# A change to a kernel

A Trainium2 kernel in raw Bass for eight cores. Each change is traced through the code before it is run; then its result is given, and at the end why.

## The inputs

The reference program's inputs, by name, type and shape, before any split over the cores:

~~~text
L0_attn_hidden_states: float32 [8, 2048, 1024]
L0_attn_Wq: float32 [256, 1024]
L0_attn_Wk: float32 [256, 1024]
L0_attn_Wv: float32 [1024, 1024]
L0_attn_Wo: float32 [1024, 1024]
L0_attn_g_weight: float32 [64]
L0_ffn_W1: float32 [4096, 1024]
L0_ffn_b1: float32 [4096]
L0_ffn_W2: float32 [1024, 4096]
L0_ffn_b2: float32 [1024]
~~~

## The kernel

This version passes the check below. Parts that the changes do not touch are left out, as marked.

~~~python
import contextlib
import math
import numpy as np
import concourse.bass as bass
import concourse.mybir as mybir
from concourse.bass_utils import run_bass_kernel_spmd
F32 = mybir.dt.float32
BF16 = mybir.dt.bfloat16
AF = mybir.ActivationFunctionType
ALU = mybir.AluOpType
AX = mybir.AxisListType.X
T = 2048
D = 1024
E = 64
FF = 4096
NT = 16
KD = 8
NI = 32
NJ = 32
SC = 1.0 / math.sqrt(32.0)
BI = 4.0 / math.sqrt(32.0)
KB = 1024
SBUF_BASE = 16512
EMPTIED_BY = {"q": "D", "k": "D", "qk": "D", "qg": "A", "qv": "AD", "s": "A",
              "vk": "AD", "v": "A", "kx": "A", "q2": "A", "vv": "A", "v1": "A", "t": "A",
              "wo": "D", "th": "D"}
TH_SLOT = 26
def ln_tile(i):
    return {0: 5, 1: 6, 2: 8, 3: 9}.get(i, i + 7 if i <= 8 else None)
LN_LATE = {0: 4, 2: 7, 4: 10}
def turned_first(i):
    t = ln_tile(i - 1) if i else None
    return () if t is None else (t,)
def turned_late(i):
    return (LN_LATE[i],) if i in LN_LATE else ()
def own_unit(n):
    if 16 <= n < 28:
        return ("kx", n)
    return ("v", n) if n % 16 == 15 else ("vk", n)
def side_unit(i):
    B, ph = i // 4, i % 4
    if i < 16:
        base = 16 + 4 * (B - 1)
        if B == 0:
            return (None, None, ("qk", 1), ("qg", 1))[ph]
        return (("vv", base), ("qk", B + 1), ("qv", B + 1), ("v1", base + 3))[ph]
    elif B < 7 and ph in (1, 2):
        return (("qk", "qg")[ph - 1], B + 1)
    return None
def side_value(B):
    return 16 + 4 * (B - 2) + 2
def value_unit(n):
    if not 16 <= n < 28:
        return own_unit(n)
    m, r = divmod(n - 16, 4)
    return (("vv", n), ("vv", n - 1), ("qv", m + 2), ("v1", n))[r]
def square_unit(B):
    return ("qv" if 2 <= B <= 4 else "qg", B)
N_FIRST = 17
N_SETUP = 26
def unit_table():
    order = [("q", 0), ("k", 0), ("qg", 0)]
    for i in range(NI):
        order += [("s", i)]
        if i == 0:
            order += [("vk", 0)]
        order += [("t", t) for t in turned_first(i)]
        if i + 1 < NI:
            order += [own_unit(i + 1)]
            if (i + 1) % 16:
                order += [("q2", i + 1)]
        order += [("t", t) for t in turned_late(i)]
        if i >= 19:
            order += [("wo", i - 3)]
        if side_unit(i) is not None:
            order += [side_unit(i)]
        if i == TH_SLOT:
            order += [("th", 0)]
    return order + [("wo", 29), ("wo", 30), ("wo", 31)]
UNITS = unit_table()
UID = {u: n for n, u in enumerate(UNITS)}
A_DONE = []
D_DONE = []
for _kind, _n in UNITS:
    A_DONE.append((A_DONE[-1] if A_DONE else 0) + ("A" in EMPTIED_BY[_kind]))
    D_DONE.append((D_DONE[-1] if D_DONE else 0) + ("D" in EMPTIED_BY[_kind]))
PAIR_NO = [(n - UID[("s", 31)]) % 2 for n in range(len(UNITS))]
assert PAIR_NO[UID[("wo", 28)]] == 1
PAIR_NO[UID[("wo", 29)]] = 1
PAIR_NO[UID[("wo", 30)]] = 2
PAIR_NO[UID[("wo", 31)]] = 1
LAST_ON_PAIR = [max([m for m in range(n) if PAIR_NO[m] == PAIR_NO[n]], default=None)
                for n in range(len(UNITS))]
LOADS = [("a1", n) for n in range(16)] + [("t1", n) for n in range(12)]
LOADS += [("t2", 0), ("t1", 12), ("t2", 1), ("t1", 13), ("t2", 2), ("t1", 14),
          ("t2", 3), ("t1", 15)]
LOADS += [("t2", n) for n in range(4, 16)]
LID = {x: n for n, x in enumerate(LOADS)}
STG = [n % 2 for n in range(28)] + [None] * (len(LOADS) - 28)
for _n in range(12, 16):
    STG[LID[("t1", _n)]] = _n % 2
for _n in range(16):
    STG[LID[("t2", _n)]] = (3, 2, 3, 2, 0, 1, 0, 1, 4, 5, 0, 1, 4, 5, 0, 1)[_n]
ORD = [STG[:n + 1].count(STG[n]) for n in range(len(LOADS))]
GP_Q = {3: 1, 6: 2, 10: 3, 14: 4, 18: 5, 22: 6, 26: 7}
GP_LOADS = {8: [0, 1], 25: [16], 26: [17], 30: [18]}
# ... lines 107 to 110 left out
T_PE = 4
# ... lines 112 to 114 left out
def updates(i):
    return i + 1 if i < 15 else i
NU = 16
NG = 2 * NU
PRODUCTS = ("P1", "P7", "P5", "P6", "P2", "P4", "P3")
def up_order():
    order = []
    for g in range(NG):
        for name in PRODUCTS:
            if name not in ("P7", "P4"):
                order.append((g, name))
            elif g >= 2:
                order.append((g - 1, name))
        if g == 0:
            order += [(0, "P7"), (0, "P4")]
    return order + [(NG - 1, "P7"), (NG - 1, "P4")]
UP_NO = {x: n + 1 for n, x in enumerate(up_order())}
DOWN_NO = {}
# ... lines 133 to 138 left out
OUT = []
# ... lines 140 to 145 left out
def out_no(q, name):
    return 4 * q + [x[0] for x in OUT[4 * q:4 * q + 4]].index(name)
LAST_OF = {"C11": "P2", "C22": "P7", "C12": "P3", "C21": "P4"}
ROW_SUM_AT = {21: "T1", 23: "T2", 25: "T4", 27: "T3"}
SIGN_AT = {20: 0, 22: 1, 24: 2, 26: 3, 28: 4, 29: 5, 30: 6, 31: 7}
def build_program():
    nc = bass.Bass("TRN2", target_bir_lowering=False)
    x_d = nc.dram_tensor("x", [T, D], F32, kind="ExternalInput").ap()
    wqk_d = nc.dram_tensor("wqk", [2, 128, KD, 256], F32, kind="ExternalInput").ap()
    wv_d = nc.dram_tensor("wv", [2, KD, 128, 512], F32, kind="ExternalInput").ap()
    wo_d = nc.dram_tensor("wo", [KD, 2, 128, 512], F32, kind="ExternalInput").ap()
    g_d = nc.dram_tensor("g128", [128, 1], F32, kind="ExternalInput").ap()
    w1_d = nc.dram_tensor("w1r", [16, 4, 128, 512], F32, kind="ExternalInput").ap()
    b1_d = nc.dram_tensor("b1r", [128, 32], F32, kind="ExternalInput").ap()
    w2_d = nc.dram_tensor("w2r", [16, 4, 128, 512], F32, kind="ExternalInput").ap()
    b2_d = nc.dram_tensor("b2r", [1, D], F32, kind="ExternalInput").ap()
    out_d = nc.dram_tensor("out", [T, D], F32, kind="ExternalOutput").ap()
    res_scr = nc.dram_tensor("res_scr", [T, D], F32, kind="Internal").ap()
    h_scr = nc.dram_tensor("h_scr", [NJ, 128, 4, 256], BF16, kind="Internal").ap()
    def at(name, shape, dt, off_kb):
        return nc.alloc_sbuf_tensor_at(name, shape, dt,
                                       offset=SBUF_BASE + int(off_kb * KB))
# ... lines 168 to 194 left out
    du2 = at("du2", [128, 512], F32, 182)
    res = at("res", [128, 4, 512], F32, 36)
    xs = at("xs", [128, 2, 512], F32, 44)
    rst = at("rst", [128, 3, D], F32, 64)
    wqk = at("wqk_sb", [128, 2, KD, 256], BF16, 76)
    wv = at("wv_sb", [128, 2, KD, 512], BF16, 84)
    xr = at("xr", [128, 4, D], F32, 60)
    xn_tm = at("xn_tm", [128, 2, D], BF16, 200)
    ident = at("ident", [128, 128], BF16, 196.25)
    hio = at("hio", [128, 8], F32, 48.25)
    htmp = at("htmp", [128, 8], F32, 48.5)
    hmask = at("hmask", [128, 8], F32, 48.75)
    wo = at("wo_sb", [128, KD, D], BF16, 100)
    yT = at("yT", [128, NT, KD, 128], BF16, 116)
    qblk = at("qblk", [128, 2, 8, 512], BF16, 148)
    qkT = at("qkT", [128, 2, 2, 512], BF16, 164)
    vk = at("vk", [128, 2, 1024], BF16, 168)
    v2 = at("v2", [128, 12, 512], BF16, 48)
    kf0 = at("kf0", [128, 2, 8, 8, 16], BF16, 172)
    kf1 = at("kf1", [128, 2, 2, 128], BF16, 176)
    qf0 = at("qf0", [128, 2, 8, 128], BF16, 177)
    Am = at("Am", [128, 2, 8, 128], BF16, 181)
    qf1 = at("qf1", [128, 2, 2, 512], BF16, 185)
    st0 = at("st0", [128, 512], BF16, 189)
    st1 = at("st1", [128, 2, 256], BF16, 190)
    ysq = at("ysq", [128, 512], BF16, 191)
    ytm = at("ytm", [128, 2, 512], BF16, 192)
    L0 = at("L0", [128, 8, 8, 16], BF16, 194)
    L1 = at("L1", [128, 8, 8], BF16, 196)
    KX = at("KX", [128, 8, 64], BF16, 196.5)
    tril05 = at("tril05", [128, 128], BF16, 197.75)
    tio = at("tio", [128, 8, 16], F32, 198)
    Ix = at("Ix", [128, 8, 25], BF16, 198.5)
    Bh = at("Bh", [128, 8], F32, 199)
    mio = at("mio", [128, 2, 4], F32, 199.25)
    mtmp = at("mtmp", [128, 4], F32, 199.5)
    m1 = at("m1", [128, 2, 4], F32, 199.75)
    C_G, C_EPS, C_BI, C_Z, C_O, C_J = 0, 1, 2, 3, 4, 12
    C_S1, C_S2, C_TH, C_T1, C_T1N, C_T2, C_T2N = 5, 6, 7, 8, 9, 10, 11
    C_A1, C_A2 = 16, 32
    C_B1 = 48
    C_ST = 80
    C_MV = 104
    C_SD = 108
    C_RC = 110
    C_SS = 112
    C_SR = 128
    C_RI = 144
    C_ONES = 256
    def cc(col, n=1):
        return consts[:, col:col + n]
    nc.const_aps.register(F32, 0.0, cc(C_Z))
    nc.const_aps.register(F32, 1.0, cc(C_O))
    pSS = nc.alloc_psum_tensor("pSS", [128, 1024], F32)
    pST = nc.alloc_psum_tensor("pST", [128, 1024], F32)
    pY = nc.alloc_psum_tensor("pY", [128, 1024], F32)
    pW = nc.alloc_psum_tensor("pW", [128, 1024], F32)
    def set_of(g):
        return (pSS, pST) if g == 0 or g % 2 else (pW, pY)
    def set_before(g):
        return {0: None, 1: 0, 2: None}.get(g, g - 2)
    def up_bank(g, name):
        v, w = set_of(g)
        return {"C11": v[:, 0:512], "C12": v[:, 512:1024],
                "C21": w[:, 0:512], "C22": w[:, 512:1024]}[name]
    def down_bank(q, name):
        v, w = (pSS, pST) if q % 2 else (pW, pY)
        return {"C11": v[:, 0:512], "C12": v[:, 512:1024],
                "C21": w[:, 0:512], "C22": w[:, 512:1024]}[name]
    def h_part(q, u, par, half):
        return hP[u // 8][:, q % 4, 2 * (u % 8) + par, half, :]
    def h_parts(q, jh, par, half):
        return hP[jh][:, q % 4, par:16:2, half, :]
    def bank(key, half=0):
        t = (pSS, pW, pY)[PAIR_NO[UID[key]]]
        return t[:, 512 * half:512 * half + 512]
    def banks(key):
        return (pSS, pW, pY)[PAIR_NO[UID[key]]][:]
    ctx = contextlib.ExitStack()
    def S(name):
        return ctx.enter_context(nc.semaphore(name))
    class Ring:
        def __init__(self, name, k):
            self.s = [S(f"{name}{n}") for n in range(k)]
        def inc(self, dma, i):
            dma.then_inc(self.s[i % len(self.s)], 16)
        def wait_done(self, e, i):
            e.wait_ge(self.s[i % len(self.s)], 16 * (i // len(self.s) + 1))
    dC = S("dC"); dB2 = S("dB2"); dX = Ring("dX", 4); dA2 = Ring("dA2", 3)
    dQK = [S("dQK0"), S("dQK1")]; dV0 = [S("dV0a"), S("dV0b")]; dV1 = [S("dV1a"), S("dV1b")]; dWO = S("dWO")
    dQS = S("dQS"); dQP = S("dQP"); dQR = S("dQR"); dYT = Ring("dYT", 2); dXS = Ring("dXS", 2)
    dRS = Ring("dRS", 3); dRL = Ring("dRL", 4); dO = Ring("dO", 4)
    dL = [S(f"dL{n}") for n in range(6)]
    sIO = S("sIO"); gMK = S("gMK"); sMS = S("sMS"); sSU = S("sSU")
    sLB = S("sLB"); sLA = S("sLA"); sLS = S("sLS"); sLR = S("sLR"); sXN = S("sXN")
    pWU = S("pWU"); pYD = S("pYD"); pU = S("pU")
    pTH = S("pTH"); pT = S("pT"); pP = S("pP"); pD = S("pD"); pDU = S("pDU")
    aT = S("aT"); aW = S("aW"); aYS = S("aYS"); aRS = S("aRS"); aS0 = S("aS0")
    sA1 = S("sA1"); sA1D = S("sA1D"); sA2 = [S("sA2a"), S("sA2d")]; sSG = S("sSG"); sRW = S("sRW"); aG = S("aG")
    aSD = S("aSD"); aS5 = S("aS5"); aU2 = S("aU2")
    aDS = S("aDS"); aD5 = S("aD5"); aDU = S("aDU")
    dQM = S("dQM"); dW = S("dW"); dKF = S("dKF"); dRD = S("dRD"); dRC = S("dRC")
    dNM = S("dNM"); dS1 = S("dS1"); sTR = S("sTR"); sTH = S("sTH"); sTC = S("sTC")
    sWOG = S("sWOG"); sT1 = S("sT1"); sT2 = S("sT2"); sTA = S("sTA")
    dRB = S("dRB"); dRX = S("dRX"); dOE = S("dOE"); dRU = S("dRU")
    dC12 = S("dC12"); dC22 = S("dC22"); sTS = S("sTS")
    sWA = S("sWA"); sWS = S("sWS"); sTW = S("sTW"); sTWA = S("sTWA"); sHA = S("sHA")
    sH = {"S1": S("sH1"), "S2": S("sH2"), "S3": S("sH3"), "S4": S("sH4")}
    dHS = [S("dHS0"), S("dHS1")]; dHL = Ring("dHL", 8)
    def load_done(e, key):
        n = LID[key]
        e.wait_ge(dL[STG[n]], 16 * ORD[n])
    def unit_filled(e, key):
        e.wait_ge(pWU, UID[key] + 1)
    def unit_emptied(e, key):
        if "A" in EMPTIED_BY[key[0]]:
            e.wait_ge(aW, A_DONE[UID[key]])
        if "D" in EMPTIED_BY[key[0]]:
            e.wait_ge(dW, D_DONE[UID[key]])
    def bank_free(e, key):
        m = LAST_ON_PAIR[UID[key]]
        if m is not None:
            unit_emptied(e, UNITS[m])
    def q_ready(e, B):
        unit_emptied(e, ("qk" if B else "q", B))
    def k_ready(e, B):
        unit_emptied(e, ("qk" if B else "k", B))
    TURN = (pW, pSS, pST, pY)
    def product(e, g, name):
        e.wait_ge(pP, UP_NO[(g, name)])
    def down_product(e, q, name):
        e.wait_ge(pD, DOWN_NO[(q, name)])
    def evicted(e, q, name):
        e.wait_ge(dOE, out_no(q, name) + 1)
    def turned(e, t):
        if t < T_PE:
            e.wait_ge(aT, t + 1)
        else:
            unit_emptied(e, ("t", t))
    Q_SHARE = 4
    def values(n):
        return v2[:, n - 16, :] if 16 <= n < 28 else vk[:, n % 2, 0:512]
    def q_block(e, B, heads, done):
        q_ready(e, B)
        for h in heads:
            e.dma_start(out=qblk[16 * h:16 * h + 16, B % 2, h, :],
                        in_=qkT[16 * h:16 * h + 16, B % 2, 0, :]).then_inc(done, 16)
    def sync_stream(e):
        def x_in(t):
            dX.inc(e.dma_start(out=xr[:, t % 4, :],
                               in_=x_d[t * 128:(t + 1) * 128, :]), t)
        def x_next(t):
            e.wait_ge(sXN, t + 1)
            if t == 0:
                e.wait_ge(dQK[0], 16)
            elif t <= 2:
                e.wait_ge(dV0[t - 1], 16)
            if t + 4 < NT:
                x_in(t + 4)
# ... lines 354 to 357 left out
        def q_raw(B):
            q_ready(e, B)
            for g in range(2):
                e.dma_start(out=qf1[64:128, B % 2, g, :],
                            in_=qkT[64 * g:64 * g + 64, B % 2, 0, :]).then_inc(dQR, 16)
        def y_out(i):
            e.wait_ge(dNM, i + 1)
            if i >= 2:
                dYT.wait_done(e, i - 2)
            dYT.inc(e.dma_start(
                out=yT[:, i % 16, 4 * (i // 16):4 * (i // 16) + 4, :],
                in_=ytm[:, i % 2, :].rearrange("p (b i) -> p b i", b=4, i=128),
                transpose=True), i)
        def res_out(c):
            unit_emptied(e, ("wo", 16 + c))
            dRS.inc(e.dma_start(out=res_scr[c * 128:(c + 1) * 128, :],
                                in_=rst[:, c % 3, :]), c)
        for t in range(3):
            x_next(t)
        e.wait_ge(sMS, 4)
        q_raw(0)
        for t in (3, 4):
            x_next(t)
        for i in range(NI):
            if i >= 1:
                y_out(i - 1)
            if i and i in LN_LATE:
                x_next(LN_LATE[i])
            if ln_tile(i) is not None:
                x_next(ln_tile(i))
            if side_unit(i) is not None and side_unit(i)[0] == "qk":
                q_block(e, i // 4 + 1, range(8 - Q_SHARE), dQS)
                q_raw(i // 4 + 1)
# ... lines 391 to 395 left out
        def a2_in(n):
            if n >= 3:
                e.wait_ge(sA2[(n - 3) % 2], (n - 3) // 2 + 1)
            else:
                unit_filled(e, ("wo", 31))
            dA2.inc(e.dma_start(
                out=stg2[n % 3][:].rearrange("p (m f) -> p m f", m=4, f=512),
                in_=w2_d[n].rearrange("m p f -> p m f")), n)
        for n in range(16):
            a2_in(n)
        def res_in(n):
            name, t, dh = OUT[n]
            if n >= 4:
                dO.wait_done(e, n - 4)
            dRL.inc(e.dma_start(out=res[:, n % 4, :],
                                in_=res_scr[t * 128:(t + 1) * 128,
                                            dh * 512:(dh + 1) * 512]), n)
            if n >= 2:
                e.wait_ge(dRX, n - 1)
            dXS.inc(e.dma_start(out=xs[:, n % 2, :],
                                in_=x_d[t * 128:(t + 1) * 128,
                                        dh * 512:(dh + 1) * 512]), n)
# ... lines 418 to 424 left out
    def gp_stream(e):
        e.iota(tio[:].rearrange("p a b -> p (a b)"), [[1, 128]], base=0,
               channel_multiplier=-1,
               allow_small_or_imprecise_dtypes=True).then_inc(sIO, 1)
        e.iota(hio[:], [[-16, 8]], base=0, channel_multiplier=1,
               allow_small_or_imprecise_dtypes=True).then_inc(sIO, 1)
        e.iota(mio[:, 0, :], [[-8, 4]], base=0, channel_multiplier=1,
               allow_small_or_imprecise_dtypes=True).then_inc(sIO, 1)
        e.iota(mio[:, 1, :], [[-16, 4]], base=-64, channel_multiplier=1,
               allow_small_or_imprecise_dtypes=True).then_inc(sIO, 1)
        e.wait_ge(sSU, N_FIRST)
        e.memset(m1[:], 0.0).then_inc(sMS, 1)
        e.memset(kf1[:].rearrange("p a g t -> p (a g t)"), 1.0).then_inc(sMS, 1)
        e.memset(qf1[:].rearrange("p a g t -> p (a g t)"), 1.0).then_inc(sMS, 1)
        e.memset(qblk[:, 1, :, :].rearrange("p h t -> p (h t)").bitcast(F32),
                 0.0).then_inc(sMS, 1)
        for t in range(3):
            dX.wait_done(e, t)
# ... lines 443 to 445 left out
            e.dma_start(out=wv[:, 0, 4 * n:4 * n + 4, :],
                        in_=wv_d[0, 4 * n:4 * n + 4].rearrange("k p f -> p k f")
                        ).then_inc(dV0[n], 16)
        def wo_in(n):
            e.dma_start(
                out=wo[:, 2 * n:2 * n + 2, :].rearrange("p k (h f) -> p (k h) f",
                                                        h=2, f=512),
                in_=wo_d[2 * n:2 * n + 2].rearrange("k h p f -> p (k h) f")
            ).then_inc(dWO, 16)
        def load(n):
            kind, u = LOADS[n]
            before = [m for m in range(n) if STG[m] == STG[n]]
            if before:
                was, wu = LOADS[before[-1]]
                if was == "a1" and wu in A1_DVE:
                    e.wait_ge(sA1D, A1_DVE.index(wu) + 1)
                elif was == "a1":
                    e.wait_ge(sA1, A1_ACT.index(wu) + 1)
                else:
                    e.wait_ge({"t1": sT1, "t2": sT2}[was], wu + 1)
            if kind == "t2" and u < 2:
                e.wait_ge(sA2[1], 7 + u)
            if kind == "t2" and u in (8, 9):
                product(e, NG - 1, "P4")
            src = w1_d[u] if kind in ("a1", "t1") else w2_d[u]
            e.dma_start(out=stg[STG[n]][:].rearrange("p (m f) -> p m f", m=4, f=512),
                        in_=src.rearrange("m p f -> p m f")).then_inc(dL[STG[n]], 16)
        for i in range(NI):
            am = Am[:, i % 2, :, :]
            unit_emptied(e, ("s", i))
            e.affine_select(am, am, [[0, 8], [1, 128]], ALU.is_ge, 0.0, base=0,
                            channel_multiplier=-1).then_inc(gMK, 1)
            if i < 2:
                e.dma_start(out=wv[:, 1, 4 * i:4 * i + 4, :],
                            in_=wv_d[1, 4 * i:4 * i + 4].rearrange("k p f -> p k f")
                            ).then_inc(dV1[i], 16)
            if i in GP_Q:
                q_block(e, GP_Q[i], range(8 - Q_SHARE, 8), dQP)
            if i in (4, 5, 6, 10):
                wo_in({4: 0, 5: 1, 6: 2, 10: 3}[i])
            if i == 7:
                e.dma_start(out=wqk[:, 1, :, :], in_=wqk_d[1]).then_inc(dQK[1], 16)
            if i == 10:
                e.dma_start(out=b2bc[:], in_=b2_d.broadcast_to([128, D])).then_inc(dB2, 16)
            for n in GP_LOADS.get(i, []):
                load(n)
        for n in range(19, len(LOADS)):
            load(n)
        for par in range(2):
            e.wait_ge(dHS[par], 16 * NU)
        for q in range(4):
            down_product(e, q, "C22" if q < 2 else "P4")
            for jh in range(2):
                dHL.inc(e.dma_start(
                    out=hP[jh][:, q, :, :, :].rearrange("p j h t -> p j (h t)"),
                    in_=h_scr[16 * jh:16 * jh + 16, :, q, :].rearrange(
                        "j p x -> p j x")), 2 * q + jh)
    def vec_stream(e):
        su = [0]
        def pub(ins):
            su[0] += 1
            ins.then_inc(sSU, 1)
        def fence():
            e.wait_ge(sSU, su[0])
        def ln_a(t):
            dX.wait_done(e, t)
            s6 = C_ST + 12 * (t % 2)
            e.bn_stats(cc(s6, 6), xr[:, t % 4, 0:512]).then_inc(sLB, 1)
            e.bn_stats(cc(s6 + 6, 6), xr[:, t % 4, 512:1024]).then_inc(sLB, 1)
            e.wait_ge(sLB, 2 * t + 2)
            e.bn_aggr(cc(C_MV + 2 * (t % 2), 2), cc(s6, 12)).then_inc(sLA, 1)
        def ln_b(t):
            e.wait_ge(sLS, t + 1)
            e.reciprocal(cc(C_RC + t % 2), cc(C_SD + t % 2)).then_inc(sLR, 1)
            if t >= T_PE + 2:
                unit_filled(e, ("t", t - 2))
            elif t >= 2:
                e.wait_ge(pT, t - 1)
            e.wait_ge(sLR, t + 1)
            e.tensor_scalar(xn_tm[:, t % 2, :], xr[:, t % 4, :],
                            cc(C_MV + 2 * (t % 2)), cc(C_RC + t % 2),
                            ALU.subtract, ALU.mult).then_inc(sXN, 1)
        pub(e.memset(cc(C_EPS), 1e-5))
        pub(e.memset(cc(C_BI), BI))
        pub(e.memset(cc(C_Z), 0.0))
        pub(e.memset(cc(C_O), 1.0))
        pub(e.memset(consts[:, C_ONES:C_ONES + 128], 1.0))
        e.wait_ge(sIO, 2)
        t2 = tio[:].rearrange("p a b -> p (a b)")
        pub(e.tensor_single_scalar(ident[:], t2, 0.0, ALU.is_equal))
        pub(e.tensor_single_scalar(Ix[:, :, 0:16], tio[:], 0.0, ALU.is_equal))
        pub(e.tensor_single_scalar(Ix[:, :, 16:25], tio[:, :, 0:9], 0.0,
                                   ALU.is_equal))
        pub(e.tensor_single_scalar(htmp[:], hio[:], 0.0, ALU.is_ge))
        fence()
        pub(e.scalar_tensor_tensor(hmask[:], hio[:], 15.0, htmp[:], ALU.is_le,
                                   ALU.mult))
        pub(e.tensor_reduce(Bh[:], Ix[:, :, 0:16], AX, ALU.add))
        pub(e.tensor_copy(L0[:, :, 0, :], Ix[:, :, 0:16]))
        ixw = Ix[:, :, 1:17]
        window = bass.AP(ixw.tensor, ixw.offset,
                         [list(ixw.ap[0]), [25, 8], [1, 7], [1, 16]])
        pub(e.tensor_tensor(L0[:, :, 1:8, :],
                            Ix[:, :, 0:16].unsqueeze(2).broadcast_to([128, 8, 7, 16]),
                            window, ALU.add))
        pub(e.tensor_tensor(L1[:], Ix[:, :, 0:8], Ix[:, :, 8:16], ALU.add))
        pub(e.tensor_copy(KX[:, :, 0:24], Ix[:, :, 0:24]))
        pub(e.tensor_copy(KX[:, :, 24:48], Ix[:, :, 1:25]))
        fence()
        pub(e.scalar_tensor_tensor(KX[:, :, 48:64], Ix[:, :, 0:16], 2.0,
                                   Bh[:].unsqueeze(2).broadcast_to([128, 8, 16]),
                                   ALU.mult, ALU.subtract))
        assert su[0] == N_FIRST
        ln_a(0)
        ln_a(1)
        ln_b(0)
        ln_a(2)
        ln_b(1)
        ln_a(3)
        ln_b(2)
        ln_b(3)
        e.wait_ge(sIO, 4)
        e.wait_ge(sMS, 1)
        pub(e.tensor_scalar(mtmp[0:32], mio[0:32, 0, :], 0.0, 1.0 / 32, ALU.is_ge,
                            ALU.mult))
        pub(e.tensor_scalar(mtmp[32:64], mio[32:64, 0, :], 32.0, 1.0 / 32, ALU.is_ge,
                            ALU.mult))
        pub(e.tensor_scalar(mtmp[64:128], mio[64:128, 1, :], 0.0, 0.25, ALU.is_ge,
                            ALU.mult))
        fence()
        pub(e.scalar_tensor_tensor(m1[0:32, 0, :], mio[0:32, 0, :], 7.0, mtmp[0:32],
                                   ALU.is_le, ALU.mult))
        pub(e.scalar_tensor_tensor(m1[32:64, 1, :], mio[32:64, 0, :], 39.0,
                                   mtmp[32:64], ALU.is_le, ALU.mult))
        pub(e.scalar_tensor_tensor(
            m1[64:128, :, :], mio[64:128, 1, :].unsqueeze(1).broadcast_to([64, 2, 4]),
            15.0, mtmp[64:128].unsqueeze(1).broadcast_to([64, 2, 4]), ALU.is_le,
            ALU.mult))
        pub(e.memset(m1[32:33, 0, :], 1.0))
        pub(e.memset(m1[0:1, 1, :], 1.0))
        pub(e.tensor_scalar(tril05[:], t2, 0.0, 0.5, ALU.is_ge, ALU.mult))
        assert su[0] == N_SETUP
        def empty_first(kind, half):
            unit_filled(e, (kind, 0))
            e.tensor_copy(qkT[:, 0, half, :], bank((kind, 0))).then_inc(dW, 1)
        def empty_qk(B):
            unit_filled(e, ("qk", B))
            e.tensor_copy(qkT[:, B % 2, :, :].rearrange("p a t -> p (a t)"),
                          banks(("qk", B))).then_inc(dW, 1)
        def empty_kx(n):
            key = own_unit(n)
            if key[0] == "vk":
                unit_filled(e, key)
                e.tensor_copy(vk[:, n % 2, 512:1024], bank(key, 1)).then_inc(dW, 1)
        def empty_v(B):
            unit_filled(e, ("qv", B))
            e.tensor_copy(values(side_value(B)), bank(("qv", B), 1)).then_inc(dW, 1)
        def features_k(i):
            b = i % 2
            key = own_unit(i)
            if key[0] == "vk":
                e.wait_ge(dW, D_DONE[UID[key]])
            else:
                unit_emptied(e, key)
            kx = vk[:, b, 512:1024].rearrange("p (h f) -> p h f", h=8, f=64)
            k16 = kx[:, :, 0:16]
            p0 = list(k16.ap[0])
            e.tensor_tensor(kf0[:, b, :, 0, :], k16, kx[:, :, 48:64], ALU.mult)
            e.tensor_tensor(
                kf0[:, b, :, 2:8:2, :],
                bass.AP(k16.tensor, k16.offset, [p0, [64, 8], [0, 3], [1, 16]]),
                bass.AP(k16.tensor, k16.offset + 2, [p0, [64, 8], [2, 3], [1, 16]]),
                ALU.mult)
            e.tensor_tensor(
                kf0[:, b, :, 1:8:2, :],
                bass.AP(k16.tensor, k16.offset, [p0, [64, 8], [0, 4], [1, 16]]),
                bass.AP(k16.tensor, k16.offset + 24, [p0, [64, 8], [2, 4], [1, 16]]),
                ALU.mult)
            o1 = kf1[:, b, :, :]
            q1 = list(o1.ap[0])
            e.tensor_tensor(
                bass.AP(o1.tensor, o1.offset, [q1, [160, 2], [8, 4], [1, 8]]),
                bass.AP(k16.tensor, k16.offset, [p0, [256, 2], [64, 4], [1, 8]]),
                bass.AP(k16.tensor, k16.offset + 8, [p0, [256, 2], [64, 4], [1, 8]]),
                ALU.mult)
            e.tensor_copy(
                bass.AP(o1.tensor, o1.offset + 64, [q1, [128, 2], [16, 4], [1, 16]]),
                bass.AP(k16.tensor, k16.offset, [p0, [256, 2], [64, 4], [1, 16]])
            ).then_inc(dKF, 1)
        def rms_and_scale(i):
            b = i % 2
            e.wait_ge(aRS, i + 1)
            ri = cc(C_RI + 8 * b, 8)
            e.reciprocal(ri, cc(C_SR + 8 * b, 8)).then_inc(dRC, 1)
            if i >= 2:
                dYT.wait_done(e, i - 2)
            e.wait_ge(dRC, i + 1)
            e.tensor_tensor(
                ytm[:, b, :].rearrange("p (h f) -> p h f", h=8, f=E),
                pY[:, 512 * b:512 * b + 512].rearrange("p (h f) -> p h f", h=8, f=E),
                ri.unsqueeze(2).broadcast_to([128, 8, E]), ALU.mult).then_inc(dNM, 1)
        def square_sums(i):
            b = i % 2
            e.wait_ge(aYS, i + 1)
            e.tensor_reduce(cc(C_SS + 8 * b, 8),
                            ysq[:].rearrange("p (h f) -> p h f", h=8, f=E),
                            AX, ALU.add).then_inc(dRD, 1)
        def empty_wo(i):
            c = i - 16
            unit_filled(e, ("wo", i))
            if c >= 3:
                dRS.wait_done(e, c - 3)
            if c == 0:
                e.wait_ge(dB2, 16)
            e.tensor_tensor(rst[:, c % 3, :], banks(("wo", i)), b2bc[:],
                            ALU.add).then_inc(dW, 1)
        def abs_sum(key, col):
            load_done(e, key)
            e.tensor_reduce(cc(col), stg[STG[LID[key]]][:], AX, ALU.add,
                            apply_absolute_value=True).then_inc(sA1D, 1)
        def sum_part(i):
            if i in A1_SLOT and A1_SLOT.index(i) in A1_DVE:
                n = A1_SLOT.index(i)
                abs_sum(("a1", n), C_A1 + n)
        def abs_sum2(n):
            dA2.wait_done(e, n)
            e.tensor_reduce(cc(C_A2 + n), stg2[n % 3][:], AX, ALU.add,
                            apply_absolute_value=True).then_inc(sA2[1], 1)
        def threshold(src, n, col):
            e.tensor_scalar(cc(C_TH), src, 1.0 / (FF * D), 1e-8, ALU.mult,
                            ALU.max).then_inc(sTH, 1)
            e.wait_ge(sTH, n + 1)
            e.tensor_scalar(cc(col), cc(C_TH), 0.5, None, ALU.mult).then_inc(sTC, 1)
            e.tensor_scalar(cc(col + 1), cc(C_TH), -0.5, None,
                            ALU.mult).then_inc(sTC, 1)
            e.wait_ge(sTC, 2 * n + 2)
        tern = [0]
        def ternary(dst, key, col, done, part=slice(0, 2048)):
            load_done(e, key)
            src = stg[STG[LID[key]]][:, part]
            dst = dst[:, part]
            e.tensor_single_scalar(dst, src, cc(col + 1), ALU.is_lt).then_inc(sTA, 1)
            tern[0] += 1
            e.wait_ge(sTA, tern[0])
            last = e.scalar_tensor_tensor(dst, src, cc(col), dst, ALU.is_gt,
                                          ALU.subtract)
            if part.stop == 2048:
                last.then_inc(done, 1)
        def ternary1(u, part=slice(0, 2048)):
            if u == 1:
                unit_filled(e, own_unit(31))
            if u == 2:
                for c in (13, 14, 15):
                    dRS.wait_done(e, c)
            if u >= 3:
                product(e, 2 * (u - 3) + 1, "P4")
            ternary(w1c[u % 3][:, 0:4, :].rearrange("p m f -> p (m f)"),
                    ("t1", u), C_T1, sT1, part)
        def sums1(u):
            w = w1c[u % 3]
            e.wait_ge(sT1, u + 1)
            e.tensor_tensor(w[:, 4, :], w[:, 2, :], w[:, 3, :], ALU.add).then_inc(sWA, 1)
            e.wait_ge(sWA, 2 * u + 1)
            e.tensor_tensor(w[:, 5, :], w[:, 4, :], w[:, 0, :],
                            ALU.subtract).then_inc(sWA, 1)
            e.tensor_tensor(w[:, 2, :], w[:, 0, :], w[:, 2, :], ALU.subtract)
            e.wait_ge(sWA, 2 * u + 2)
            e.tensor_tensor(w[:, 6, :], w[:, 1, :], w[:, 5, :],
                            ALU.subtract).then_inc(sWS, 1)
        def ternary2(u):
            load_done(e, ("t2", u))
            e.wait_ge(sSG, u + 1)
            dst = wr[u][:].rearrange("p j f -> p (j f)")
            e.scalar_tensor_tensor(dst, stg[STG[LID[("t2", u)]]][:], cc(C_T2), dst,
                                   ALU.is_gt, ALU.min).then_inc(sT2, 1)
        def row_sum(name, p):
# ... lines 722 to 739 left out
        def add12(g):
            product(e, g, "P3")
            e.wait_ge(aU2, g + 1)
            b = up_bank(g, "C12")
            e.tensor_tensor(b, b, u2[:, g % 2, :], ALU.add).then_inc(dC12, 1)
        def add22(g):
            product(e, g, "P7")
            e.wait_ge(aS5, g + 1)
            m = set_before(g)
            if m is not None:
                e.wait_ge(aG, 2 * m + 2)
            e.tensor_tensor(up_bank(g, "C22"), up_bank(g, "C21"), s5[:, g % 2, :],
                            ALU.add).then_inc(dC22, 1)
        empty_first("q", 0)
        q_ready(e, 0)
        for h in range(8):
            e.tensor_scalar(qblk[:, 0, h, :], qkT[:, 0, 0, :], hmask[:, h:h + 1], None,
                            ALU.mult).then_inc(dQM, 1)
        empty_first("k", 1)
        ln_a(4)
        e.wait_ge(sMS, 2)
        for i in range(NI):
            B = i // 4
# ... lines 763 to 765 left out
            if i == 0:
                empty_kx(0)
                features_k(0)
            if ln_tile(i) is not None:
                ln_a(ln_tile(i))
            if 1 <= i < 19:
# ... lines 772 to 774 left out
            if i % 16 < 15:
                e.wait_ge(pU, updates(i))
                e.tensor_tensor(
                    st1[:].rearrange("p g (j f) -> p g j f", j=4, f=E),
                    pST[:, 512:1024].rearrange("p (g j f) -> p g j f", g=2, j=4, f=E),
                    m1[:].unsqueeze(3).broadcast_to([128, 2, 4, E]),
                    ALU.mult).then_inc(dS1, 1)
            if (i + 1) % 16 < 15 and i + 1 < NI:
                features_k(i + 1)
            if ln_tile(i) is not None:
                ln_b(ln_tile(i))
            if i < 19:
                square_sums(i)
                if side_unit(i) is not None and side_unit(i)[0] == "qk":
                    empty_qk(B + 1)
                if side_unit(i) is not None and side_unit(i)[0] == "qv":
# ... lines 791 to 803 left out
            if i in (16, 17):
                e.wait_ge(dWO, 64)
                e.wait_ge(dC, 32)
                for k in range(4 * (i - 16), 4 * (i - 16) + 4):
                    e.tensor_scalar(wo[:, k, :], wo[:, k, :], cc(C_G), None,
                                    ALU.mult).then_inc(sWOG, 1)
            if i == TH_SLOT - 1:
                e.wait_ge(sA1, len(A1_ACT))
                e.wait_ge(sA1D, len(A1_DVE))
                e.tensor_reduce(cc(C_S1), cc(C_A1, 16), AX, ALU.add).then_inc(sTR, 1)
            if i == TH_SLOT:
                unit_filled(e, ("th", 0))
# ... lines 816 to 832 left out
        for g in range(2, NG):
# ... lines 834 to 845 left out
            if g == 18:
                e.wait_ge(sA2[0], 8)
                e.wait_ge(sA2[1], 8)
                e.tensor_reduce(cc(C_S2), cc(C_A2, 16), AX, ALU.add).then_inc(sTR, 1)
            if g == 19:
                e.wait_ge(pTH, 1)
# ... lines 852 to 856 left out
        def sums2(u, name):
# ... lines 858 to 862 left out
            elif name == "T2":
                e.wait_ge(sTWA, u + 1)
                e.tensor_tensor(t2, w[:, 3, :], t1, ALU.subtract).then_inc(sTW, 1)
            elif name == "T3":
                if u == NU - 1:
# ... lines 868 to 872 left out
            else:
                e.tensor_tensor(t4, w[:, 2, :], t2, ALU.subtract).then_inc(sTW, 1)
        hs = [0]
        def own_sum(ins):
            hs[0] += 1
            ins.then_inc(sHA, 1)
# ... lines 879 to 912 left out
        def out_part(n):
# ... lines 914 to 917 left out
            dXS.wait_done(e, n)
            e.tensor_tensor(r, r, xs[:, n % 2, :], ALU.add).then_inc(dRX, 1)
            e.wait_ge(dRX, n + 1)
            if q >= 2 and name == "C22":
                e.wait_ge(aD5, q - 1)
                e.tensor_tensor(r, r, ds5[:], ALU.add).then_inc(dRU, 1)
                e.wait_ge(dRU, 2 * (q - 2) + 1)
            if q >= 2 and name == "C12":
                e.wait_ge(aDU, q - 1)
                e.tensor_tensor(r, r, du2[:], ALU.add).then_inc(dRU, 1)
                e.wait_ge(dRU, 2 * (q - 2) + 2)
            down_product(e, q, name if q < 2 else LAST_OF[name])
            src = "C21" if q >= 2 and name == "C22" else name
            e.tensor_tensor(r, down_bank(q, src), r, ALU.add).then_inc(dOE, 1)
        for n in range(4):
            out_part(n)
# ... lines 934 to 949 left out
    def sca_stream(e):
        e.wait_ge(sSU, 4)
        e.activation(cc(C_J), cc(C_Z), AF.Sqrt)
        def ln_sqrt(t):
            e.wait_ge(sLA, t + 1)
            e.activation(cc(C_SD + t % 2), cc(C_MV + 2 * (t % 2) + 1), AF.Sqrt,
                         bias=cc(C_EPS)).then_inc(sLS, 1)
        def empty_own(n):
            key = own_unit(n)
            unit_filled(e, key)
            if key[0] in ("vk", "v"):
                ins = e.copy(vk[:, n % 2, 0:512], bank(key))
            else:
                ins = e.copy(vk[:, n % 2, 512:1024], bank(key))
            ins.then_inc(aW, 1)
        def empty_turned(t):
            unit_filled(e, ("t", t))
            e.copy(xnT[:, t, :, :].rearrange("p k f -> p (k f)"),
                   banks(("t", t))).then_inc(aW, 1)
        def features_q(n):
            unit_filled(e, ("q2", n))
            e.activation(qf0[:, n % 2, :, :].rearrange("p h f -> p (h f)"),
                         banks(("q2", n)), AF.Square).then_inc(aW, 1)
# ... lines 973 to 985 left out
        def rms_sqrt(i):
            e.wait_ge(dRD, i + 1)
            e.activation(cc(C_SR + 8 * (i % 2), 8), cc(C_SS + 8 * (i % 2), 8), AF.Sqrt,
                         scale=1.0 / E, bias=cc(C_EPS)).then_inc(aRS, 1)
        def abs_sum(key, col, done):
            load_done(e, key)
            buf = stg[STG[LID[key]]][:]
            e.activation(buf, buf, AF.Abs, accum_out=cc(col)).then_inc(done, 1)
        def sum_part(i):
            if i in A1_SLOT and A1_SLOT.index(i) in A1_ACT:
                n = A1_SLOT.index(i)
                abs_sum(("a1", n), C_A1 + n, sA1)
        def turn_out(t):
            e.wait_ge(pT, t + 1)
            e.copy(xnT[:, t, :, :].rearrange("p k f -> p (k f)"),
                   TURN[t][:]).then_inc(aT, 1)
# ... lines 1002 to 1005 left out
        turn_out(3)
        e.wait_ge(sMS, 3)
        empty_side(("qg", 0))
        for i in range(NI):
# ... lines 1010 to 1044 left out
        def seed(g):
            product(e, g, "P1")
            if g == 2:
                unit_emptied(e, ("wo", 30))
            elif g:
                e.wait_ge(aG, 2 * set_before(g) + 2)
            e.copy(up_bank(g, "C21"), up_bank(g, "C11")).then_inc(aSD, 1)
        def keep5(g):
            product(e, g, "P5")
            if g >= 2:
                e.wait_ge(dC22, g - 1)
            e.copy(s5[:, g % 2, :], up_bank(g, "C12")).then_inc(aS5, 1)
        def keep_u2(g):
            product(e, g, "P6")
            if g >= 2:
                e.wait_ge(dC12, g - 1)
            e.copy(u2[:, g % 2, :], up_bank(g, "C21")).then_inc(aU2, 1)
# ... lines 1062 to 1078 left out
        def abs_sum2(n):
            dA2.wait_done(e, n)
            buf = stg2[n % 3][:]
            e.activation(buf, buf, AF.Abs, accum_out=cc(C_A2 + n)).then_inc(sA2[0], 1)
        def sign2(u):
            load_done(e, ("t2", u))
            if u == 0:
                e.wait_ge(sTC, 4)
# ... lines 1087 to 1100 left out
            e.activation(wr[u][:].rearrange("p j f -> p (j f)"),
                         stg[STG[LID[("t2", u)]]][:], AF.Sign,
                         bias=cc(C_T2)).then_inc(sSG, 1)
        def spill(g, par):
            if g % 2:
                e.wait_ge(aG, 2 * g + 1 + par)
                e.dma_start(out=h_scr[g - 1 + par].rearrange("p k x -> p (k x)"),
                            in_=hst[:, par, :]).then_inc(dHS[par], 16)
        def final_out(n):
            name, t, dh = OUT[n]
            e.wait_ge(dOE, n + 1)
            dO.inc(e.dma_start(out=out_d[t * 128:(t + 1) * 128,
                                         dh * 512:(dh + 1) * 512],
                               in_=res[:, n % 4, :]), n)
# ... lines 1115 to 1165 left out
    def ten_stream(e):
        def proj_q_or_k(dst, B, o):
            hf, t0 = B // 4, 4 * (B % 4)
            for kd in range(KD):
                mm = e.matmul(dst, wqk[:, hf, kd, o:o + 128],
                              xnT[:, t0:t0 + 4, kd, :],
                              start=(kd == 0), stop=(kd == KD - 1))
            return mm
        def proj_v(dst, n):
            hf, c = n // 16, n % 16
            for sem in (dV0, dV1)[hf]:
                e.wait_ge(sem, 16)
            turned(e, c)
            for kd in range(KD):
                mm = e.matmul(dst, xnT[:, c, kd, :], wv[:, hf, kd, :],
                              start=(kd == 0), stop=(kd == KD - 1))
            return mm
        def own(n):
# ... lines 1184 to 1188 left out
            if key[0] != "v":
                k_ready(e, B)
                mm = e.matmul(bank(key, 1 if key[0] == "vk" else 0),
                              qkT[:, B % 2, 1, 128 * c4:128 * c4 + 128],
                              KX[:].rearrange("p h f -> p (h f)"),
                              start=True, stop=True)
            mm.then_inc(pWU, 1)
        def spread_q(n):
            key = ("q2", n)
            B, c4 = n // 4, n % 4
            bank_free(e, key)
            q_ready(e, B)
            for h in range(8):
                mm = e.matmul(banks(key)[:, 128 * h:128 * h + 128],
                              L0[:, h, :, :].rearrange("p o i -> p (o i)"),
                              qkT[:, B % 2, 0, 128 * c4:128 * c4 + 128],
                              start=True, stop=True)
            mm.then_inc(pWU, 1)
        def turn(dst, t):
            e.wait_ge(sXN, t + 1)
            for kd in range(KD):
                mm = e.matmul(dst[:, 128 * kd:128 * kd + 128],
                              xn_tm[:, t % 2, 128 * kd:128 * kd + 128], ident[:],
                              start=True, stop=True)
            return mm
        def turn_unit(t):
            bank_free(e, ("t", t))
            turn(banks(("t", t)), t).then_inc(pWU, 1)
        def first(kind, o):
            key = (kind, 0)
            if kind == "q":
                e.wait_ge(dQK[0], 16)
                for t in range(4):
                    turned(e, t)
            proj_q_or_k(bank(key), 0, o).then_inc(pWU, 1)
        def side(key):
# ... lines 1225 to 1238 left out
            else:
                q_ready(e, n)
                mm = e.matmul(bank(key)[0:64, :], L1[:].rearrange("p h i -> p (h i)"),
                              qkT[:, n % 2, 0, :], start=True, stop=True)
                if kind == "qv":
                    mm = proj_v(bank(key, 1), side_value(n))
            mm.then_inc(pWU, 1)
        def scores(i):
            B, c4 = i // 4, i % 4
            key = ("s", i)
            bank_free(e, key)
            if c4 == 0:
                if B == 0:
                    e.wait_ge(dQM, 8)
                else:
                    e.wait_ge(dQS, 16 * (8 - Q_SHARE) * B)
                    e.wait_ge(dQP, 16 * Q_SHARE * B)
                k_ready(e, B)
            for n in range(2):
                mm = e.matmul(bank(key, n),
                              qkT[:, B % 2, 1, 128 * c4:128 * c4 + 128],
                              qblk[:, B % 2, 4 * n:4 * n + 4,
                                   128 * c4:128 * c4 + 128],
                              start=True, stop=True)
            mm.then_inc(pWU, 1)
        def y_before(i):
            b, B, c4 = i % 2, i // 4, i % 4
            yb = pY[:, 512 * b:512 * b + 512]
            if i >= 2:
                e.wait_ge(dNM, i - 1)
            unit_emptied(e, value_unit(i))
            e.matmul(yb, tril05[:], values(i), start=True, stop=False,
                     skip_group_check=True)
            if i % 16 == 0:
                return
            unit_emptied(e, ("q2", i))
            if c4 == 0 or i % 16 == 1:
                unit_emptied(e, square_unit(B))
                e.wait_ge(dQR, 32 * (B + 1))
            e.wait_ge(aS0, updates(i - 1))
            e.wait_ge(dS1, updates(i - 1))
            for g in range(2):
                e.matmul(yb[:, 256 * g:256 * g + 256],
                         qf1[:, B % 2, g, 128 * c4:128 * c4 + 128],
                         st1[:, g, :], start=False, stop=False,
                         skip_group_check=True)
            for h in range(8):
                e.matmul(yb[:, E * h:E * h + E], qf0[:, b, h, :],
                         st0[:, E * h:E * h + E], start=False, stop=False,
                         skip_group_check=True)
        def y_within(i):
            b = i % 2
            yb = pY[:, 512 * b:512 * b + 512]
            e.wait_ge(gMK, i + 1)
            for h in range(8):
                mm = e.matmul(yb[:, E * h:E * h + E], Am[:, b, h, :],
                              values(i)[:, E * h:E * h + E], start=False, stop=True,
                              skip_group_check=True)
            mm.then_inc(pYD, 1)
        def update(i):
            b = i % 2
            first = i % 16 == 0
            e.wait_ge(dKF, updates(i))
            for h in range(8):
                e.matmul(pST[:, E * h:E * h + E],
                         kf0[:, b, h, :, :].rearrange("p o i -> p (o i)"),
                         values(i)[:, E * h:E * h + E], start=(first and h == 0),
                         stop=True, skip_group_check=True)
            for g in range(2):
                mm = e.matmul(pST[:, 512 + 256 * g:768 + 256 * g], kf1[:, b, g, :],
                              values(i)[:, 256 * g:256 * g + 256],
                              start=(first and g == 0), stop=True,
                              skip_group_check=True)
            mm.then_inc(pU, 1)
        def proj_out(i):
            key = ("wo", i)
            c = i - 16
            if i == 30:
                e.wait_ge(dNM, 32)
            else:
                bank_free(e, key)
            dYT.wait_done(e, i)
            e.wait_ge(sWOG, KD)
            for dh in range(2):
                for k in range(KD):
                    mm = e.matmul(bank(key, dh), yT[:, c, k, :],
                                  wo[:, k, 512 * dh:512 * dh + 512],
                                  start=(k == 0), stop=(k == KD - 1))
            mm.then_inc(pWU, 1)
        e.wait_ge(sSU, N_FIRST)
        for t in range(T_PE):
            turn(TURN[t][:], t).then_inc(pT, 1)
        first("q", 0)
        first("k", 128)
        side(("qg", 0))
        for i in range(NI):
            more = i + 1 < NI
            scores(i)
            if i == 0:
                own(0)
                own(1)
                e.wait_ge(sSU, N_SETUP)
            y_before(i)
            for t in turned_first(i):
# ... lines 1343 to 1360 left out
            else:
                proj_out(i - 3)
                y_within(i)
            if side_unit(i) is not None:
                side(side_unit(i))
            if i == TH_SLOT:
                bank_free(e, ("th", 0))
                e.wait_ge(sTR, 1)
                e.matmul(bank(("th", 0))[:, 0:1], consts[:, C_ONES:C_ONES + 128],
                         cc(C_S1), start=True, stop=True).then_inc(pWU, 1)
        def up(g, name):
            u, p = g // 2, g % 2
            m = set_before(g)
            if name == "P1":
                e.wait_ge(sT1, u + 1)
                if g == 0:
                    unit_emptied(e, ("s", 31))
                elif g == 2:
                    unit_emptied(e, ("wo", 31))
                else:
                    e.wait_ge(aG, 2 * m + 1)
# ... lines 1382 to 1393 left out
            elif name == "P2" and g == 19:
                e.wait_ge(aG, 2 * m + 2)
                e.wait_ge(sTR, 2)
                e.matmul(up_bank(g, "C22")[:, 0:1], consts[:, C_ONES:C_ONES + 128],
                         cc(C_S2), start=True, stop=True).then_inc(pTH, 1)
            dst = up_bank(g, {"P1": "C11", "P2": "C11", "P5": "C12", "P3": "C12",
                              "P6": "C21", "P7": "C21", "P4": "C21"}[name])
            blk = {"P1": 0, "P2": 1, "P3": 6, "P4": 3, "P5": 4, "P6": 5, "P7": 2}[name]
            a, b = slice(8 * p, 8 * p + 4), slice(8 * p + 4, 8 * p + 8)
            for kd in range(4):
# ... lines 1404 to 1413 left out
                mm = e.matmul(dst, w1c[u % 3][:, blk, 128 * kd:128 * kd + 128], rows,
                              start=(kd == 0 and name in ("P1", "P5")),
                              stop=(kd == 3), skip_group_check=True)
            mm.then_inc(pP, 1)
        for g in range(NG):
# ... lines 1419 to 1430 left out
        def plain(q, u):
# ... lines 1432 to 1434 left out
            for par in range(2):
                for half in range(2):
                    for dh in range(2):
                        name = (("C11", "C12"), ("C21", "C22"))[half][dh]
                        mm = e.matmul(down_bank(q, name), h_part(q, u, par, half),
                                      wr[u][:, 2 * par + dh, :],
                                      start=(u == 0 and par == 0),
                                      stop=(u == NU - 1 and par == 1),
                                      skip_group_check=True)
                        if u == NU - 1 and par == 1:
                            mm.then_inc(pD, 1)
# ... lines 1446 to 1453 left out
        def down(q, name):
# ... lines 1455 to 1475 left out
            for u in range(NU):
# ... lines 1477 to 1487 left out
                mm = e.matmul(dst, rows, cols,
                              start=(u == 0 and name in ("P1", "P5")),
                              stop=(u == NU - 1), skip_group_check=True)
            mm.then_inc(pD, 1)
        for q in range(2, 8):
# ... lines 1493 to 1502 left out
def kernel(L0_attn_hidden_states, L0_attn_Wq, L0_attn_Wk, L0_attn_Wv,
           L0_attn_Wo, L0_attn_g_weight, L0_ffn_W1, L0_ffn_b1, L0_ffn_W2,
           L0_ffn_b2):
    def f32(a):
        return np.asarray(a, dtype=np.float32)
    def packed(a):
        return np.ascontiguousarray(a)
# ... lines 1510 to 1515 left out
    g128 = packed(np.tile(f32(L0_attn_g_weight), 2).reshape(128, 1))
# ... lines 1517 to 1532 left out
~~~

## The check

Each version is built for the chip and then run in the instruction-level simulator with its race detector on. The run must end, and the outputs must be finite and agree with the reference within bounds. A version can fail by a data race, a semaphore race, a deadlock, NaN or inf, wrong values, a read of memory that it has not written, or a refusal by the build. The simulator fills memory that was never written with NaN and refuses most reads of bytes that still belong to an earlier tile. The race detector takes semaphore waits and drains, with what follows from them, as order. Queue order serves between TensorE's matmuls and transposes, except in the row-tile case below; on another engine it does not order a compute instruction's write after an earlier compute instruction's read, whatever the distance. It also counts as data races, when nothing orders them, two engines on one PSUM bank and 32-partition quadrant, reads included; two matmuls from different row tiles of one tiling mode into one bank and quadrant; and two Pool instructions in which different Q7 cores both read or both write the same 16 partitions, the cores being counted from each operand's start partition. A wait on an engine's compute instruction covers its earlier compute instructions. Most reads of SBUF or PSUM bytes last written under another tensor's name are refused, padding included.

## Change 1, to the kernel above

~~~diff
--- before.py
+++ after.py
@@ -57,7 +57,7 @@
 def square_unit(B):
     return ("qv" if 2 <= B <= 4 else "qg", B)
 N_FIRST = 17
-N_SETUP = 26
+N_SETUP = 25
 def unit_table():
     order = [("q", 0), ("k", 0), ("qg", 0)]
     for i in range(NI):
@@ -222,7 +222,6 @@
     L0 = at("L0", [128, 8, 8, 16], BF16, 194)
     L1 = at("L1", [128, 8, 8], BF16, 196)
     KX = at("KX", [128, 8, 64], BF16, 196.5)
-    tril05 = at("tril05", [128, 128], BF16, 197.75)
     tio = at("tio", [128, 8, 16], F32, 198)
     Ix = at("Ix", [128, 8, 25], BF16, 198.5)
     Bh = at("Bh", [128, 8], F32, 199)
@@ -285,7 +284,7 @@
     dQS = S("dQS"); dQP = S("dQP"); dQR = S("dQR"); dYT = Ring("dYT", 2); dXS = Ring("dXS", 2)
     dRS = Ring("dRS", 3); dRL = Ring("dRL", 4); dO = Ring("dO", 4)
     dL = [S(f"dL{n}") for n in range(6)]
-    sIO = S("sIO"); gMK = S("gMK"); sMS = S("sMS"); sSU = S("sSU")
+    sIO = S("sIO"); gMK = S("gMK"); gHF = S("gHF"); sMS = S("sMS"); sSU = S("sSU")
     sLB = S("sLB"); sLA = S("sLA"); sLS = S("sLS"); sLR = S("sLR"); sXN = S("sXN")
     pWU = S("pWU"); pYD = S("pYD"); pU = S("pU")
     pTH = S("pTH"); pT = S("pT"); pP = S("pP"); pD = S("pD"); pDU = S("pDU")
@@ -473,6 +472,8 @@
         for i in range(NI):
             am = Am[:, i % 2, :, :]
             unit_emptied(e, ("s", i))
+            e.tensor_scalar(am, am, 0.5, None, ALU.add).then_inc(gHF, 1)
+            e.wait_ge(gHF, i + 1)
             e.affine_select(am, am, [[0, 8], [1, 128]], ALU.is_ge, 0.0, base=0,
                             channel_multiplier=-1).then_inc(gMK, 1)
             if i < 2:
@@ -583,7 +584,6 @@
             ALU.mult))
         pub(e.memset(m1[32:33, 0, :], 1.0))
         pub(e.memset(m1[0:1, 1, :], 1.0))
-        pub(e.tensor_scalar(tril05[:], t2, 0.0, 0.5, ALU.is_ge, ALU.mult))
         assert su[0] == N_SETUP
         def empty_first(kind, half):
             unit_filled(e, (kind, 0))
@@ -1266,9 +1266,6 @@
             yb = pY[:, 512 * b:512 * b + 512]
             if i >= 2:
                 e.wait_ge(dNM, i - 1)
-            unit_emptied(e, value_unit(i))
-            e.matmul(yb, tril05[:], values(i), start=True, stop=False,
-                     skip_group_check=True)
             if i % 16 == 0:
                 return
             unit_emptied(e, ("q2", i))
@@ -1280,7 +1277,7 @@
             for g in range(2):
                 e.matmul(yb[:, 256 * g:256 * g + 256],
                          qf1[:, B % 2, g, 128 * c4:128 * c4 + 128],
-                         st1[:, g, :], start=False, stop=False,
+                         st1[:, g, :], start=(g == 0), stop=False,
                          skip_group_check=True)
             for h in range(8):
                 e.matmul(yb[:, E * h:E * h + E], qf0[:, b, h, :],
@@ -1290,15 +1287,18 @@
             b = i % 2
             yb = pY[:, 512 * b:512 * b + 512]
             e.wait_ge(gMK, i + 1)
+            unit_emptied(e, value_unit(i))
             for h in range(8):
                 mm = e.matmul(yb[:, E * h:E * h + E], Am[:, b, h, :],
-                              values(i)[:, E * h:E * h + E], start=False, stop=True,
+                              values(i)[:, E * h:E * h + E],
+                              start=(i % 16 == 0 and h == 0), stop=True,
                               skip_group_check=True)
             mm.then_inc(pYD, 1)
         def update(i):
             b = i % 2
             first = i % 16 == 0
             e.wait_ge(dKF, updates(i))
+            unit_emptied(e, value_unit(i))
             for h in range(8):
                 e.matmul(pST[:, E * h:E * h + E],
                          kf0[:, b, h, :, :].rearrange("p o i -> p (o i)"),
~~~

### Trace

1. Hunks in order.
- `N_SETUP` goes from 26 to 25.
- The SBUF tensor `tril05` (256 bytes per partition at 197.75) is removed.
- A semaphore `gHF` is added.
- `gp_stream` gains an in-place `e.tensor_scalar(am, am, 0.5, None, ALU.add)` and a wait on `gHF` before `affine_select`.
- `vec_stream` loses the publish of `tril05`.
- `y_before` loses the wait on `value_unit(i)` and the opening matmul into `yb`.
- Its `g` loop now has `start=(g == 0)`.
- `y_within` gains the value wait, and `start=(i % 16 == 0 and h == 0)`.
- `update` gains the value wait.

2. Setup count. Up to `assert su[0] == N_FIRST` there are five memsets, four single-scalar operations (9), then `hmask`, `Bh`, `L0`, `L0`, `L1`, `KX`, `KX` (16) and the last `KX` part (17). After it come three `mtmp` (20), three `m1` products (23) and two `m1` memsets (25). The assert holds at 25. TensorE's `e.wait_ge(sSU, N_SETUP)` is therefore reachable and still covers the final `m1` memset. VectorE reads `m1` for `st1` after `e.wait_ge(pU, updates(i))`, and update 0 is issued after that TensorE wait, so this read keeps its order.

3. Is the arithmetic the same? The old term used 0.5 where `tio` (free index minus partition) is at least 0. The `affine_select` keeps entries under `[[0, 8], [1, 128]]` with multiplier -1 and base 0, that is t minus s at least 0, and puts 0.0 elsewhere. Adding 0.5 before it gives A + 0.5 on the kept triangle and 0 off it, for all eight heads. The old sum was A·v plus 0.5·v on the same triangle. With `BI` = 4/sqrt(32) = 0.7071, whose square is 0.5, the size of A is near 0.5 if the left-out ACT code squares it; the sum is near 1. It is now rounded once more to bf16, at most 2^-8 near 1, random in sign, and `rms_and_scale` normalises afterwards. That is of the order of the errors of other bf16 operands, so a breach of the bounds is not indicated.

4. The Pool instruction. `am` is SBUF, [128, 8, 128] bf16, with an immediate scalar; no PSUM operand and no transcendental. The Trainium skill counts `tensor_scalar` among VectorE's operations and does not list it by name for GpSimd, though it describes ordinary elementwise work there; nothing stated forbids it. Input and output are the same bytes with the same pattern.

For i = 0: `unit_emptied(e, ("s", 0))` waits for ScalarE's write, `tensor_scalar` rewrites slot 0, `gHF` becomes 1, `wait_ge(gHF, 1)` passes, the select runs and `gMK` becomes 1. For i = 16 the wait is for 17, and for i = 31 it is for 32, each equal to the increments so far. One engine raises it, so no other increment can meet the wait. The read and the overwrite by the select are thus both ordered after the addition. Both instructions start at partition 0 and span 128, so each Q7 core stays on its own 16 partitions.

5. Can slot reuse race with the new Pool access? At i = 2, `am` is slot 0 again. ScalarE's refill must follow y_within(0), whose matmuls read the slot; its lines are left out. Whatever completion of y_within(0) it takes brings `e.wait_ge(gMK, 1)` with it, and the select is itself behind `gHF`. The new access adds nothing outside that chain. TensorE reads only after `gMK`, so it sees the final bytes.

6. PSUM bits, i % 16 nonzero. Take i = 1: `yb` is `pY[:, 512:1024]`, 2 KiB, one bank. The `g` = 0 matmul has `start` true and writes columns 0:256. By the Trainium skill's PSUM page, that clears the bits of the whole bank over the written quadrants and overwrites its own columns. `g` = 1 finds clear bits on 256:512 and overwrites. All 512 columns by 128 partitions are now written; the eight `qf0` matmuls and the eight in `y_within` add. A second start in that trip would lose the partial sum: `i % 16 == 0` is false for 1, 17 and 31, so none occurs.

7. PSUM bits, i = 0 and 16. `y_before` returns after the `dNM` wait with no matmul. In `y_within`, `h` = 0 has `start` true: it clears the bank and writes columns 0:64; `h` = 1 to 7 overwrite their own disjoint 64 columns. Complete coverage, with no stale data from i = 14 or from the turned tile in `pY`. `update` already uses this form on `pST`.

8. Is `pY` free at the first write? For i >= 2, `e.wait_ge(dNM, i - 1)` stays ahead of both the `g` matmul and `y_within`. `dNM` i-1 is the scaling of trip i-2, which follows `aRS`, `dRD` and `aYS`, so ScalarE's square is covered as well. For i = 0 and 1 the earlier user is `TURN[3]`; `first("q", 0)` waits for `turned` 0 to 3, and ScalarE's copy precedes `aT` 4. Closed.

9. The moved wait: who reads `values(i)`? The printed readers are `y_within` and `update`, and each now has `unit_emptied(e, value_unit(i))` ahead of its matmuls, so the order of those two in the left-out part of the loop does not matter. For i = 0 the unit is ("vk", 0): `aW` and `dW` are both awaited. For 18 it is ("qv", 2), whose VectorE copy fills `values(18)`; `D` is awaited. For 31 it is ("v", 31), `A`. For 15, no update is published, and `y_within` has its own wait.

10. Did anything else lean on the wait at the old place? In `y_before` the remaining reads are `qf0` (wait on ("q2", i)), `qf1` (square unit, and `dQR` 32·(B+1)), `st0` and `st1` (`aS0`, `dS1`). Each has its own wait, and i = 17 takes the `i % 16 == 1` branch. The banks of `scores`, `spread_q`, `proj_out` and the other printed users go through `bank_free`. `update(i)` overwrites `pST` after its readers: `y_before(i)` waited for `aS0` and `dS1`; at 16, `y_before(15)` had waited for 15 of each. In `own`, `k_ready` is printed and part is left out; the removed wait concerned unit i, whereas `own` there serves i+1.

11. Overwrites of `vk`: `empty_own(n)` waits for `unit_filled` of unit n, issued in trip n-1, after the reads of trip n-2; a wait on TensorE covers its earlier instructions. Removing one reader shortens that list.

12. Deadlock? The value wait only moves later in TensorE's queue, and instructions formerly behind it are released earlier. The new Pool wait is met by the instruction just before it. No cycle arises.

13. Names: no printed line still uses `tril05`, and nothing new is allocated at its bytes. Semaphores rise by one; the printed list is well under 256.

14. Weighing. No fault was followed to a failure. The riskiest new access is the in-place Pool addition, closed by `e.wait_ge(gHF, i + 1)` before the select and `gMK` before TensorE; next is the moved start flag, closed by the one start per trip in steps 6 and 7. Residual doubts are the operand rules of the Pool instruction and the extra rounding. The forecast is that the check is passed.

Verdict before the run: it passes the check (chance of passing: 88 in 100).

### Result

The version passed the check. It also gave the right result on a Trainium2 chip.

## Why change 1 passed

A near version failed with a data race:

~~~text
RaceCondition: Single-core race (core 0)
READ(vk_108) without proper synchronization with prior op WRITE(vk_108) which is Activation instruction #14, but this READ is only synchronized with Activation instructions through #13.
Prior Instruction I-7273 : ACT TensorCopy out=[dt.bfloat16@vk_108_set:[[2048, 128], [1, 512]]] in=[dt.float32@pW_set:[[1024, 128], [1, 512]]]  update:S[aW]++1
Current Instruction I-614 :  PE Matmult out=[dt.float32@pST_set:[[1024, 128], [1, 64]]] in=[dt.bfloat16@vk_108_set:[[2048, 128], [1, 64]], dt.bfloat16@kf0_110_set:[[2048, 128], [1, 128]]] start_tensor_calc=True stop_tensor_calc=True tile_size=(128, 128) tile_position=(0, 0) 
~~~

From that version to this one:

~~~diff
--- before.py
+++ after.py
@@ -1299,4 +1299,5 @@
             first = i % 16 == 0
             e.wait_ge(dKF, updates(i))
+            unit_emptied(e, value_unit(i))
             for h in range(8):
                 e.matmul(pST[:, E * h:E * h + E],
~~~

The most fragile place is the value wait taken out of `y_before`. There, `unit_emptied(e, value_unit(i))` stood ahead of the `tril05` matmul and so covered every later TensorE read of `values(i)` in the trip. With that matmul gone, two printed readers remain: `y_within` and `update`. In this version each has its own `unit_emptied(e, value_unit(i))`.

The near version lacked the line in `update` only. Its message names a PE matmul into `pST` that reads `vk` with `kf0`. The prior write is the ACT copy from `pW` into `vk` that raises `aW`. The form matches `update` and `empty_own`. The read was ordered only through Activation instruction #13, while the writer was #14.

`e.wait_ge(dKF, updates(i))` could not help. It follows VectorE's features, made from `vk[:, b, 512:1024]`, and the printed `features_k` wait for a "vk" unit is on `dW`, not on ScalarE's `aW`. The wait in `y_within` is too late if `update` is issued first, as the message implies; the call order is left out.

The deciding rule comes from the check's statement and the message: engines are ordered by semaphore waits. The Trainium skill likewise says that engines synchronise only through semaphores. The start flags and the Pool addition also held: each trip has one start per `pY` bank, and `gHF` orders the addition before the select.

The trace in hindsight. Step 9 decided it: it named both remaining readers of `values(i)` and the wait each now has, which is the line the near version lacked. Two asides are false, though neither bears on the verdict. Step 7 has `y_before` return after the `dNM` wait, which trip 0 does not make (`if i >= 2`). Step 10 sends every printed bank user through `bank_free`, but `proj_out(30)` waits for `dNM` 32 instead and `first` does not call it. Step 14 ranked the in-place Pool addition and the start flag as riskiest, while the near run shows the `update` read was the exposed place. Steps 5, 8, 9 and 11 leaned partly on left-out lines: ScalarE's refill of `Am`, the square sums after trip 18, the calls of `update`, and where `own` is issued. The result settles the doubts about the Pool `tensor_scalar` and the extra rounding for the check, and the chip run gave the right result as well.

To carry over. When an instruction is removed together with the semaphore wait in front of it, list every later read on that engine of the same bytes and give the first of them a wait on the producer. A wait on the work of a third engine, neither the reader's nor the writer's, covers those bytes only if that work is itself ordered after their writer.
